# A change to a kernel

A Trainium2 kernel in raw Bass. Each change is traced through the code before it is run; then its result is given, and at the end why.

## The inputs

From the reference program:

~~~python
kernel_name = 'mk_conv_preact_d2_conv_nchw192_r2_4ca40f'
~~~

The reference program's inputs, by name, type and shape:

~~~text
x: float32 [4, 96, 128, 128]
L0_conv_ln_w: float32 [96]
L0_conv_ln_b: float32 [96]
L0_conv_q_w: float32 [96, 96]
L0_conv_q_dw: float32 [96, 1, 3, 3]
L0_conv_kv_w: float32 [48, 96]
L0_conv_kv_dw: float32 [48, 1, 3, 3]
L0_conv_proj_w: float32 [96, 96]
L0_conv_temperature: float32 [8, 1, 1]
L1_conv_w1: float32 [96, 96, 1, 1]
L1_conv_w3: float32 [96, 96, 3, 3]
L1_conv_w5: float32 [96, 96, 5, 5]
L1_conv_wd: float32 [96, 96, 3, 3]
L1_conv_wf: float32 [96, 384, 1, 1]
~~~

## The kernel

This version passes the check below. Parts that the changes do not touch are left out, as marked.

~~~python
from contextlib import ExitStack
import concourse.bass as bass
from concourse import mybir
def build_program(nc, x, ln_w, ln_b, q_w, q_dw, kv_w, kv_dw, proj_w, temperature, w1, w3, w5, wd, wf, out):
    f32, f16, i32 = mybir.dt.float32, mybir.dt.float16, mybir.dt.int32
    ALU = mybir.AluOpType
    ACT = mybir.ActivationFunctionType
    AX = mybir.AxisListType
    B, C, H, W = x.shape
    P = 128
    HEADS, GROUPS = 8, 32
    CG = C // GROUPS
    KV = kv_w.shape[0]
    KC = KV // 2
    HD = C // HEADS
    CO = C + KV
    QK = C + KC
    PX = H * W
    EPS = 1e-5
    BANK = 512
    AR = BANK // W
    AT = H // AR
    AD = 4
    NP = CO + C
    DC = 6
    DK = CO // DC
    DM = 3 * DC
    BW = 129
    GR = 8
    GS = H // GR
    VP = 32
    SR = 8
    SS = H // SR
    SI = SR + 4
    WP = W + 4
    TAPS = 25
    XP = 2
    XL = SR * W // BANK
    YSCALE = 64.0
    WTOP = 4096.0
    KIND_TAPS = (2, 3, 3)
    KIND_AT = (0, 2, 5)
    TERMS = (((1, None), (3, None)), ((0, None), (2, 1), (4, 3)), ((0, 1), (2, 3), (4, None)))
    FOLD = [t for kind in TERMS for t in kind]
    HR = SR // 2
    HC = W // 2
# ... lines 47 to 58 left out
    TWO_ROWS = [(0, True), (2, True), (4, False), (5, True), (7, False)]
    LOWS = {}
    for rk, ck in MEM:
        if ck == 0:
            LOWS[rk, ck] = [(rt, 0, P, k) for k, (rt, _) in enumerate(TWO_ROWS)
# ... lines 64 to 67 left out
    NLOW = len(TWO_ROWS) + 16
    ctx = ExitStack()
    with ctx:
        def sb(name, shape, dt=f32):
            return ctx.enter_context(nc.sbuf_tensor(name, shape, dt))
        START = 4
        counted = []
        def sem(name):
            counted.append(ctx.enter_context(nc.semaphore(name)))
            return counted[-1]
        def plain_sem(name):
            return ctx.enter_context(nc.semaphore(name))
# ... lines 80 to 88 stand in the diff
        ident = sb("ident", [P, P])
        center = sb("center", [C, C])
        gmean = sb("gmean", [C, C])
        pT = sb("pT", [C, C])
        cbias = sb("cbias", [P, CO])
        stats = sb("stats", [C, AT, 6])
        small = sb("small", [P, 64])
        edge = sb("edge", [C, 4, SS])
        emask = sb("emask", [C, 2, SS])
        vr = sb("vr", [P, AD, AR])
        sd = sb("sd", [P, AD, AR])
# ... lines 100 to 111 stand in the diff
        vs = work[:, 6040:6040 + 2 * GR * VP].rearrange("p (i r c) -> p i r c", i=2, r=GR)
        Qf = Q[:, :, :].rearrange("p c h -> p (c h)")
        halfs = lambda k: Qf[:, k * HALF:(k + 1) * HALF].bitcast(f16)
        hi = [halfs(i) for i in range(2)]
# ... lines 116 to 118 left out
        y2 = Qf[0:C, 7 * HALF:7 * HALF + SI * WP].rearrange("p (r w) -> p r w", w=WP)
        rsum = Qf[0:C, 7 * HALF + SI * WP:7 * HALF + (SI + ROWS[0]) * WP].rearrange("p (r w) -> p r w", w=WP)
        assert 7 * HALF + (SI + ROWS[0]) * WP <= CO * H
        csum = work[0:C, 0:SI * COLS[0]].rearrange("p (r w) -> p r w", w=COLS[0])
        rcsum = work[0:C, SI * COLS[0]:(SI + ROWS[0]) * COLS[0]].rearrange("p (r w) -> p r w", w=COLS[0])
        ob = work[0:C, 1920:1920 + SR * W]
        mid = [work[0:C, 4000 + i * OUTS:4000 + (i + 1) * OUTS] for i in range(3)]
# ... lines 126 to 130 left out
        def plain_views(t):
            grid = y2.rearrange("p (k s) (j c) -> p c s k j", s=2, c=2)
            return [(both(t[0:C], 1 + c), grid[:, c]) for c in range(2)]
        def sum_views(t):
            grid = rsum.rearrange("p k (j c) -> p c k j", c=2)
            return [(part_view(t[0:C], (0, 1 + c)), grid[:, c]) for c in range(2)] + \
                   [(both(t[0:C], 0), csum.rearrange("p (k s) j -> p s k j", s=2)), (part_view(t[0:C], (0, 0)), rcsum)]
        raw5 = Qf[0:C, 0:2400]
        raw3 = Qf[0:C, 2400:2400 + 864]
        rawd = Qf[0:C, 3264:3264 + 864]
# ... lines 141 to 150 stand in the diff
        wT = Qf[0:C, 9000:9000 + CO]
        wTs = Qf[0:C, 9150:9150 + CO]
        lnbb = Qf[0:C, 9300:9300 + P]
        res = Qf[:, 9500:9500 + 3 * 43].rearrange("p (k i) -> p k i", k=3)
        onesr = Qf[0:1, 9700:9700 + P]
# ... lines 156 to 169 stand in the diff
        s_y1 = sem("normed_tile")
        s_pa = sem("projected_tile")
        s_sq = sem("squared_tile")
        s_vr = sem("variance_sum")
        s_sd = sem("deviation_of_tile")
        s_rr = sem("rstd_of_tile")
        s_sqrt = sem("square_roots")
        s_pq = sem("scaled_tile")
        s_q = sem("stored_tile")
        s_T = sem("band_matrices")
        s_dw = sem("depthwise_chunk")
        s_qd = sem("stored_chunk")
        s_S = pair("gram_strip")
        s_vs = pair("value_strip")
        s_g = pair("gram_products")
        s_vt = pair("value_transposed")
# ... lines 186 to 192 stand in the diff
        s_h = sem("high_parts")
        s_l = sem("low_parts")
        s_ext = pair("parts_placed")
        EXT = 8 * 16
        NPLACES = 24
        s_cv = sem("convolved_part")
        s_m0 = sem("shared_part_copied")
        s_mid = sem("partial_outputs")
        s_res = sem("residual_added")
        s_out = sem("output_written")
# ... lines 203 to 213 stand in the diff
                self.s, self.base, self.n = s, base, 0
            def done(self, ins):
                ins.then_inc(self.s, 1)
                self.n += 1
            def value(self):
                return self.base + self.n
        @block.sync
        def _(sync):
            loads = [
# ... lines 223 to 230 left out
                (col(TEMP), bass.AP(tensor=temperature.tensor, offset=0, ap=[[1, HEADS], [0, HD], [1, 1]])),
                (rawdw[:, 0:3 * C, :].rearrange("p m d -> p (m d)"),
                 bass.AP(tensor=q_dw.tensor, offset=0, ap=[[0, P], [1, 9 * C]])),
                (rawdw[:, 3 * C:3 * CO, :].rearrange("p m d -> p (m d)"),
                 bass.AP(tensor=kv_dw.tensor, offset=0, ap=[[0, P], [1, 9 * KV]])),
            ]
            for s_ in counted:
                sync.sem_inc(s_, START)
# ... lines 239 to 251 stand in the diff
                    for ct in range(2):
                        q = 2 * row + ct
                        places.append((wp[32 * q:32 * q + 32, k, :], wh[64:C, rt + row, ct, :]))
            for ck in (1, 2):
                for q in range(3):
                    at = len(TWO_ROWS) + 8 * (ck - 1)
                    places.append((wp[32 * q:32 * q + 32, at:at + 8, :], wh[64:C, :, KIND_AT[ck] + q, :]))
            for dst, src in places:
                sync.dma_start(dst, src).then_inc(s_wt, 16)
            assert len(places) == NPLACES
            def place_low(b, m, i):
                sync.wait_ge(s_h, (b * SS + m) * 6 + 6 + START)
                sync.dma_start(hi2[i][0:C, 0:PART_END], hi[i][0:C, 0:PART_END]).then_inc(s_ext[i], 16)
                sync.wait_ge(s_l, (b * SS + m) * 6 + 6 + START)
# ... lines 266 to 269 left out
                for dst, channel, shift, start, end in copies:
                    sync.dma_start(dst[:, start:end], low[channel:channel + 32, start + shift:end + shift]).then_inc(s_ext[i], 16)
            with sync.Fori(0, B) as b:
                place_low(b, 0, 0)
                place_low(b, 1, 1)
                for m in range(SS):
                    i = m % 2
# ... lines 277 to 283 stand in the diff
                    if m < SS - 2:
                        place_low(b, m + 2, i)
            sync.wait_ge(s_out, B * SS * 16 + START)
        @block.gpsimd
        def _(pool):
            n = [0]
            def link(ins):
                n[0] += 1
                ins.then_inc(s_pool0, 1)
                pool.wait_ge(s_pool0, n[0])
# ... lines 294 to 296 left out
            link(pool.memset(center[:], -1.0 / C))
            link(pool.affine_select(out=center[:], in_=center[:], compare_op=ALU.not_equal, fill=1.0 - 1.0 / C, base=0,
# ... lines 299 to 310 left out
            link(pool.memset(res, 0.0))
            link(pool.affine_select(out=res, in_=res, compare_op=ALU.not_equal, fill=1.0, base=0,
# ... lines 313 to 320 left out
            link(pool.memset(emask[:, 0, 0:1], 0.0))
            link(pool.memset(emask[:, 1, SS - 1:SS], 0.0))
            link(pool.memset(onesr, 1.0))
            link(pool.memset(X[:, 0:XP * W], 0.0))
# ... lines 325 to 336 stand in the diff
        @block.tensor
        def _(pe):
            setup = Steps(s_pt)
            mm, tr = nc.tensor.matmul, nc.tensor.transpose
            idc = ident[0:C, 0:C]
            pe.wait_ge(s_w, NLOADS * 16)
            pe.wait_ge(s_pool0, NPOOL)
            setup.done(tr(ps[0:C, 0, 0:C], qw, idc))
            setup.done(tr(ps[0:C, 0, C:CO], kvw, ident[0:KV, 0:KV]))
# ... lines 346 to 356 stand in the diff
                    terms.append((k3[:, :, (dy - 1) * 3 + dx - 1], 1))
                if dy % 2 == 0 and dx % 2 == 0:
                    terms.append((kd[:, :, dy // 2 * 3 + dx // 2], 3))
                if t == TAPS // 2:
                    terms.append((raw1, 0))
                for m, (w, br) in enumerate(terms):
                    last = mm(ps[0:C, (4 + t // 5) % 8, t % 5 * C:(t % 5 + 1) * C], w, wfT[:, br, :],
                              start=m == 0, stop=m == len(terms) - 1)
                if t % 5 == 4:
# ... lines 366 to 374 stand in the diff
                pe.wait_ge(s_st, first + N_VG + START)
                st.done(mm(ps[0:C, 7, 0:1], gmean[:], col(VG), start=True, stop=True))
            with pe.Fori(0, B) as b:
                st = Steps(s_pst, b * NPST)
                group_means(st, b * NST)
                with pe.Fori(0, AT // AD) as t4:
                    for i in range(AD):
                        n = b * AT + t4 * AD + i
                        pe.wait_ge(s_y1, n + 1 + START)
                        pe.wait_ge(s_pq, n + 1 - AD + START)
                        for r in range(AR):
                            last = mm(ps[:, 2 * i + r // 2, r % 2 * 256:r % 2 * 256 + NP], y1[:, i, r * W:(r + 1) * W],
                                      proj[:], start=True, stop=True)
                        last.then_inc(s_pa, 1)
                with pe.Fori(0, DK // 2) as k2:
                    for i in range(2):
                        n = b * DK + k2 * 2 + i
                        pe.wait_ge(s_q, (b + 1) * AT + START)
                        pe.wait_ge(s_T, n + 1 + START)
                        pe.wait_ge(s_qd, n - 1 + START)
                        for c in range(DC):
                            o = ps[:, 4 + 2 * i + c // 3, c % 3 * H:(c % 3 + 1) * H]
                            src = Q[:, bass.ds((k2 * 2 + i) * DC + c, 1), :].rearrange("p o h -> p (o h)")
                            mm(o, T[:, i, 3 * c + 1, 0:W], src, start=True, stop=False)
                            mm(o[:, 1:H], T[:, i, 3 * c, 0:W], src[:, 0:H - 1], start=False, stop=False)
                            last = mm(o[:, 0:H - 1], T[:, i, 3 * c + 2, 0:W], src[:, 1:H], start=False, stop=True)
                        last.then_inc(s_dw, 1)
                def gram(g2, first):
                    for i in range(2):
                        n = b * (GS // 2) + g2
# ... lines 405 to 408 left out
                        last.then_inc(s_g[i], 1)
# ... lines 410 to 416 left out
                with pe.Fori(1, GS // 2) as g2:
                    gram(g2, False)
                pe.wait_ge(s_st, b * NST + N_SCALED + START)
                st.done(tr(ps[0:QK, 3, 0:QK], att[0:QK, P:P + QK], ident[0:QK, 0:QK]))
                pe.wait_ge(s_st, b * NST + N_ATT + START)
                st.done(mm(ps[:, 3, 0:C], att[0:C, 3 * P:4 * P], pT[:], start=True, stop=True))
                with pe.Fori(0, AT // 2) as t2:
                    for i in range(2):
                        for j in range(2):
                            pe.wait_ge(s_vc[j], (b + 1) * (GS // 2) + START)
                        pe.wait_ge(s_st, b * NST + N_MBLK + START)
                        pe.wait_ge(s_x1[i], b * (AT // 2) + t2 + START)
                        for j in range(AR):
# ... lines 430 to 436 stand in the diff
                        m = b * SS + m2 * 2 + i
                        for q, part in enumerate(TIME):
                            rk, ck = part
# ... lines 440 to 442 left out
                            for r_ in range(KIND_TAPS[rk]):
                                for c_ in range(KIND_TAPS[ck]):
                                    rt, ct = KIND_AT[rk] + r_, KIND_AT[ck] + c_
                                    steps.append((wh[:, rt, ct, :], window(h, r_, c_)))
                                    steps.append((wl[:, rt, ct, :], window(h2, r_, c_)))
# ... lines 448 to 453 stand in the diff
                            elif q == 1:
                                pe.wait_ge(s_mid, m * SV + START)
                            elif q == 8:
                                pe.wait_ge(s_mid, m * SV + 2 + START)
                            for k, (w, src) in enumerate(steps):
                                last = mm(ps[0:C, PSBANK[part], 0:OUTS], w, src, start=k == 0, stop=k == len(steps) - 1)
                            last.then_inc(s_cv, 1)
# ... lines 461 to 466 stand in the diff
            with act.Fori(0, B) as b:
                deviation(b * NPST + 2)
                act.wait_ge(s_st, b * NST + N_AFF + START)
                def normed(t, i):
                    act.wait_ge(s_pa, b * AT + t + 1 - AD + START)
                    act.activation(y1[:, i, :], X[:, bass.ds(t * BANK + XP * W, BANK)], ACT.Identity,
                                   bias=col(SBI), scale=col(SA)).then_inc(s_y1, 1)
                def squares(t, i):
                    act.wait_ge(s_pa, b * AT + t + 1 + START)
                    act.wait_ge(s_vr, b * AT + t - 1 + START)
                    act.activation(sq[:, i % 2], ps[:, 2 * i:2 * i + 2, :].rearrange("p b (r c) -> p (b r) c", r=2)[:, :, CO:NP],
                                   ACT.Square, scale=float(C) ** -0.5).then_inc(s_sq, 1)
                def deviations(t, i):
                    act.wait_ge(s_vr, b * AT + t + 1 + START)
                    act.activation(sd[:, i, :], vr[:, i, :], ACT.Sqrt, bias=epsc[:]).then_inc(s_sd, 1)
                with act.Fori(0, 1) as t4:
                    for i in range(AD):
                        normed(t4 * AD + i, i)
                with act.Fori(0, AT // AD - 1) as t4:
# ... lines 486 to 489 left out
                for i in range(AD):
                    squares(AT - AD + i, i)
                    deviations(AT - AD + i, i)
                with act.Fori(0, DK // 2) as k2:
                    for i in range(2):
                        act.wait_ge(s_dw, b * DK + k2 * 2 + i + 1 + START)
                        act.activation(Q[:, bass.ds((k2 * 2 + i) * DC, DC), :].rearrange("p (k c) h -> p k (c h)", k=2),
                                       ps[:, 4 + 2 * i:6 + 2 * i, 0:3 * H], ACT.Copy).then_inc(s_qd, 1)
                act.wait_ge(s_qd, (b + 1) * DK + START)
                with act.Fori(0, GS // 2) as g2:
                    n = b * (GS // 2) + g2
                    for i in range(2):
                        act.wait_ge(s_vt[i], n + START)
                        act.activation(vs[:, i, :, 0:KC], Q[:, QK:CO, bass.ds((g2 * 2 + i) * GR, GR)].rearrange("p c r -> p r c"),
                                       ACT.Copy).then_inc(s_vs[i], 1)
                    for i in range(2):
                        act.wait_ge(s_vt[i], n + 1 + START)
                        act.activation(vT[:, bass.ds((g2 * 2 + i) * 2 * P, 2 * P)], ps[:, 1 + i, 0:2 * P], ACT.Copy).then_inc(s_vc[i], 1)
                act.wait_ge(s_st, b * NST + N_DIAG + START)
                act.activation(col(DIAG, QK), col(DIAG, QK), ACT.Sqrt).then_inc(s_sqrt, 1)
# ... lines 510 to 515 stand in the diff
                    n = b * SS + m
                    act.wait_ge(s_sum, n * 2 + START)
                    act.wait_ge(s_l, n * 6 + START)
                    for lo_, hi_, bias, scale in ((0, 2, edge[:, 1, bass.ds(m, 1)], edge[:, 0, bass.ds(m, 1)]),
                                                  (2, SI - 2, col(SBI), col(SA)),
                                                  (SI - 2, SI, edge[:, 3, bass.ds(m, 1)], edge[:, 2, bass.ds(m, 1)])):
                        act.activation(y2[:, lo_:hi_, 2:2 + W],
                                       X[:, bass.ds(m * SR * W + lo_ * W, (hi_ - lo_) * W)].rearrange("p (r w) -> p r w", w=W),
                                       ACT.Identity, bias=bias, scale=scale).then_inc(s_y2, 1)
# ... lines 525 to 527 left out
                    for dst, src in plain_views(hi[i]):
                        act.activation(dst, src, ACT.Copy).then_inc(s_h, 1)
                    act.wait_ge(s_sum, n * 2 + 2 + START)
                    for dst, src in sum_views(hi[i]):
                        act.activation(dst, src, ACT.Copy).then_inc(s_h, 1)
                def shared(m, q, dst):
                    act.wait_ge(s_cv, (b * SS + m) * 9 + q + 1 + START)
                    act.wait_ge(s_mid, (b * SS + m) * SV + START)
                    act.activation(dst, ps[0:C, PSBANK[TIME[q]], 0:OUTS], ACT.Copy, scale=col(OSC)).then_inc(s_m0, 1)
                prepare(0, 0, False)
                prepare(1, 1, False)
                with act.Fori(0, SS // 2 - 1) as m2:
# ... lines 540 to 542 left out
                for i in range(2):
                    shared(SS - 2 + i, 0, mid[0])
        @block.vector
        def _(dve):
            v = nc.vector
            setup = Steps(s_dv)
            def link(steps, ins):
                steps.done(ins)
                dve.wait_ge(steps.s, steps.value())
            dve.wait_ge(s_w, NLOADS * 16)
# ... lines 553 to 608 stand in the diff
                link(st, v.bn_aggr(small[0:C, MEAN:MEAN + 2], stats[:].rearrange("p t s -> p (t s)")))
                dve.wait_ge(s_pst, pst + 1 + START)
                link(st, v.tensor_copy(col(MG), ps[0:C, 7, 0:1]))
                link(st, v.tensor_tensor(col(DEV), col(MEAN), col(MG), ALU.subtract))
                link(st, v.scalar_tensor_tensor(col(VG), col(DEV), col(DEV), col(VAR), ALU.mult, ALU.add))
                dve.wait_ge(s_sqrt, root + START)
# ... lines 615 to 631 stand in the diff
                def scaled(t, i):
                    n = b * AT + t
                    dve.wait_ge(s_sd, n + 1 + START)
                    v.reciprocal(rr[:, i, :], sd[:, i, :]).then_inc(s_rr, 1)
                    dve.wait_ge(s_rr, n + 1 + START)
                    dve.wait_ge(s_q, n - 1 + START)
                    v.tensor_tensor(pq[:, i % 2], ps[:, 2 * i:2 * i + 2, :].rearrange("p b (r c) -> p (b r) c", r=2)[:, :, 0:CO],
                                    rr[:, i, :].unsqueeze(2).broadcast_to([P, AR, CO]), ALU.mult).then_inc(s_pq, 1)
                variances(0, 0)
                with dve.Fori(0, AT // AD - 1) as t4:
# ... lines 642 to 644 left out
                for i in range(AD):
                    if i < AD - 1:
                        variances(AT - AD + i + 1, i + 1)
                    scaled(AT - AD + i, i)
                with dve.Fori(0, DK // 2) as k2:
                    for i in range(2):
                        dve.wait_ge(s_dw, b * DK + k2 * 2 + i - 1 + START)
                        dve.wait_ge(s_out, b * SS * 16 + START)
                        taps = V[:, :, bass.ds((k2 * 2 + i) * DM, DM)].rearrange("p j m -> p m j").unsqueeze(2)
                        mask = band[:].rearrange("p (i j) -> p i j", j=3).unsqueeze(1)
                        v.tensor_tensor(T[:, i].rearrange("p m (i j) -> p m i j", j=3),
                                        taps.broadcast_to([P, DM, BW // 3, 3]), mask.broadcast_to([P, DM, BW // 3, 3]),
                                        ALU.mult).then_inc(s_T, 1)
                dve.wait_ge(s_qd, (b + 1) * DK + START)
                v.memset(vs[:, :, :, KC:VP], 0.0)
                with dve.Fori(0, GS // 2) as g2:
# ... lines 661 to 670 stand in the diff
                link(st, v.tensor_scalar(col(DIAG, QK), col(DIAG, QK), 1e-24, None, ALU.max))
                dve.wait_ge(s_sqrt, b * 3 + 2 + START)
                link(st, v.reciprocal(col(RN, QK), col(DIAG, QK)))
                link(st, v.tensor_scalar(att[0:QK, P:P + QK], att[0:QK, 0:QK], col(RN, QK), None, ALU.mult))
                dve.wait_ge(s_pst, b * NPST + 3 + START)
                logits = att[0:C, 2 * P:2 * P + KC]
                link(st, v.tensor_scalar(logits, ps[0:C, 3, C:QK], col(RN), col(TEMP), ALU.mult, ALU.mult))
                link(st, v.tensor_tensor(logits, logits, amask[:], ALU.add))
                link(st, v.tensor_reduce(col(NMX), logits, AX.X, ALU.max, negate=True))
                dve.wait_ge(s_exp, b + 1 + START)
                link(st, v.reciprocal(col(RDEN), col(DEN)))
                link(st, v.tensor_scalar(att[0:C, 3 * P:4 * P].rearrange("p (j c) -> p j c", j=4)[:, :, 0:KC],
                                         att[0:C, 2 * P + 32:2 * P + 32 + KC].unsqueeze(1).broadcast_to([C, 4, KC]),
                                         col(RDEN), None, ALU.mult))
                dve.wait_ge(s_pst, b * NPST + 4 + START)
                for j in range(AR):
                    st.done(v.tensor_copy(mblk[VP * j:VP * (j + 1), j, :], ps[VP * j:VP * (j + 1), 3, 0:C]))
                with dve.Fori(0, AT // 2) as t2:
                    n = b * (AT // 2) + t2
                    for i in range(2):
# ... lines 691 to 701 stand in the diff
                for k in range(4):
                    st.done(v.tensor_scalar(edge[:, k, :], emask[:, k // 2, :], col(SA if k % 2 == 0 else SBI), None, ALU.mult))
                assert st.n == NST, st.n
                def sums(m):
                    n = b * SS + m
                    dve.wait_ge(s_y2, n * 3 + 3 + START)
                    dve.wait_ge(s_h, n * 6 + START)
                    v.tensor_tensor(rsum, y2[:, 1:SI - 1:2, :], y2[:, 2:SI:2, :], ALU.add).then_inc(s_rs, 1)
                    v.tensor_tensor(csum, y2[:, :, 1:WP - 1:2], y2[:, :, 2:WP:2], ALU.add).then_inc(s_sum, 1)
                    dve.wait_ge(s_rs, n + 1 + START)
                    v.tensor_tensor(rcsum, rsum[:, :, 1:WP - 1:2], rsum[:, :, 2:WP:2], ALU.add).then_inc(s_sum, 1)
                def lows(m, i, m2):
                    n = b * SS + m
                    dve.wait_ge(s_ext[1 - i], (b * (SS // 2) + m2) * EXT + START)
                    dve.wait_ge(s_sum, n * 2 + 2 + START)
                    views = zip(plain_views(low) + sum_views(low), plain_views(hi[i]) + sum_views(hi[i]))
                    for k, ((dst, src), (high, _)) in enumerate(views):
                        dve.wait_ge(s_h, n * 6 + k + 1 + START)
                        v.tensor_tensor(dst, src, high, ALU.subtract).then_inc(s_l, 1)
                def partial(m):
                    n = b * SS + m
# ... lines 723 to 725 left out
                    for c in range(2):
                        dve.wait_ge(s_cv, n * 9 + 2 + c + START)
                        v.scalar_tensor_tensor(mid[1 + c], bank(1 + c), col(OSC), mid[0], ALU.mult, ALU.add).then_inc(s_mid, 1)
                    dve.wait_ge(s_mid, n * SV + 2 + START)
                    dve.wait_ge(s_out, n * 16 + START)
                    for s_ in range(2):
                        dve.wait_ge(s_cv, n * 9 + 4 + s_ + START)
                        for c in range(2):
                            v.scalar_tensor_tensor(quarter[:, s_, c], bank(3 + s_).rearrange("p (k j) -> p k j", j=HC), col(OSC),
                                                   mid[1 + c].rearrange("p (k j) -> p k j", j=HC),
                                                   ALU.mult, ALU.add).then_inc(s_mid, 1)
                def final(m):
                    n = b * SS + m
                    quarter = ob.rearrange("p (k s j c) -> p s c k j", s=2, j=HC, c=2)
                    dve.wait_ge(s_res, n + 1 + START)
                    for s_ in range(2):
                        for c in range(2):
                            q = 5 + 2 * s_ + c
                            dve.wait_ge(s_cv, n * 9 + q + 1 + START)
                            v.scalar_tensor_tensor(quarter[:, s_, c], ps[0:C, PSBANK[TIME[q]], 0:OUTS].rearrange("p (k j) -> p k j", j=HC),
# ... lines 746 to 752 stand in the diff
                        m = m2 * 2 + i
                        partial(m)
                        sums(m + 2)
                        if not (first and i == 0):
# ... lines 757 to 764 left out
                with dve.Fori(1, SS // 2 - 1) as m2:
                    unit_pair(m2, False)
                for i in range(2):
                    m = SS - 2 + i
                    partial(m)
                    next_statistics(m - 1, 1 - i, SS // 2 - 1 + i)
                    final(m)
                next_statistics(SS - 1, 1, SS // 2)
# ... lines 773 to 790 left out
~~~

## The check

Each version is built for the chip and then run in the instruction-level simulator with its race detector on. The run must end, and the outputs must be finite and agree with the reference within bounds. A version can fail by a data race, a semaphore race, a deadlock, NaN or inf, wrong values, a read of memory that it has not written, or a refusal by the build. The simulator fills memory that was never written with NaN and refuses most reads of bytes that still belong to an earlier tile. The race detector takes semaphore waits and drains, with what follows from them, as order. Queue order serves between TensorE's matmuls and transposes, except in the row-tile case below; on another engine it does not order a compute instruction's write after an earlier compute instruction's read, whatever the distance. It also counts as data races, when nothing orders them, two engines on one PSUM bank and 32-partition quadrant, reads included; two matmuls from different row tiles of one tiling mode into one bank and quadrant; and two Pool instructions in which different Q7 cores both read or both write the same 16 partitions, the cores being counted from each operand's start partition. A wait on an engine's compute instruction covers its earlier compute instructions. Most reads of SBUF or PSUM bytes last written under another tensor's name are refused, padding included.

## Change 1, to the kernel above

~~~diff
--- before.py
+++ after.py
@@ -80,9 +80,14 @@
         X = sb("X", [C, (H + 2 * XP) * W])
         Q = sb("Q", [P, CO, H])
         work = sb("work", [P, 6592])
-        wh = sb("wh", [P, 8, 8, C], f16)
-        wl = sb("wl", [P, 8, 8, C], f16)
-        wp = sb("wp", [P, NLOW, C], f16)
+        W16 = sb("W16", [P, (2 * 64 + NLOW) * C], f16)
+        taps16 = lambda k: W16[:, k * 64 * C:(k + 1) * 64 * C].rearrange("p (r x c) -> p r x c", r=8, x=8)
+        wh = taps16(0)
+        wl = taps16(1)
+        wp = W16[:, 2 * 64 * C:].rearrange("p (n c) -> p n c", c=C)
+        W32 = W16[0:C].bitcast(f32)
+        FOLDED_AT = (2 * 64 + NLOW) * C // 2 - 5 * 5 * C
+        folded = W32[:, FOLDED_AT:].rearrange("p (y n) -> p y n", y=5)
         proj = sb("proj", [C, NP])
         V = sb("V", [P, 3, 3 * CO])
         band = sb("band", [P, BW])
@@ -100,12 +105,14 @@
         rr = sb("rr", [P, AD, AR])
         epsc = sb("epsc", [P, 1])
         amask = sb("amask", [C, KC])
+        tsums = sb("tsums", [C, 4, AT // 2])
         ps = ctx.enter_context(nc.psum_tensor("ps", [P, 8, BANK], f32))
         sq = work[:, 0:2 * AR * C].rearrange("p (i r c) -> p i r c", i=2, r=AR)
         pq = work[:, 768:768 + 2 * AR * CO].rearrange("p (i r c) -> p i r c", i=2, r=AR)
         y1 = work[0:C, 4000:4000 + AD * BANK].rearrange("p (i n) -> p i n", i=AD)
         att = work[:, 0:4 * P]
         mblk = work[:, 4 * P:4 * P + 4 * C].rearrange("p (j c) -> p j c", j=4)
+        junk = [work[0:C, a:a + BANK] for a in (900, 900 + BANK)]
         T = work[:, 1940:1940 + 2 * DM * BW].rearrange("p (i m x) -> p i m x", i=2, m=DM)
         vT = work[:, 1940:1940 + AT * P]
         S = work[:, 0:2 * GR * QK].rearrange("p (i r c) -> p i r c", i=2, r=GR)
@@ -141,10 +148,10 @@
         raw1 = Qf[0:C, 4128:4128 + 96]
         rawf = Qf[0:C, 4224:4224 + 384]
         wfT = Qf[0:C, 4608:4608 + 384].rearrange("p (b c) -> p b c", b=4)
-        folded = Qf[0:C, 4992:4992 + 2400]
         rawdw = Qf[:, 7392:7392 + 9 * CO].rearrange("p (m d) -> p m d", d=3)
-        rfold = Qf[0:C, 9900:9900 + 8 * 5 * C].rearrange("p (r x c) -> p r x c", r=8, x=5)
-        fast = Qf[0:C, 0:64 * C].rearrange("p (r x c) -> p r x c", r=8, x=8)
+        turned = Qf[:, 5000:5000 + 3 * CO]
+        rdiff = work[0:C, 0:4 * 5 * C].rearrange("p (k x c) -> p k x c", k=4, x=5)
+        fastrow = [W32[:, a:a + 8 * C].rearrange("p (x c) -> p x c", x=8) for a in (3 * 4 * C, 64 * C)]
         qw = Qf[0:C, 8700:8700 + 96]
         kvw = Qf[0:KV, 8796:8796 + 96]
         pw = Qf[0:C, 8892:8892 + 96]
@@ -156,14 +163,20 @@
         def col(i, n=C):
             return small[0:n, i:i + 1]
         LNW, LNB, TEMP, MEAN, VAR, MG, DEV, VG, RSTD, SA, SBI, AMAX, POW, WSC, OSC, DIAG, RN, NMX, DEN, RDEN, RES0 = range(21)
-        RT, GMAX = 24, 25
+        GMAX, FMAX = 25, 26
         def pair(name):
             return [sem(name + "0"), sem(name + "1")]
         s_w = plain_sem("weights_loaded")
+        UG = 4
+        s_first = [plain_sem("first_rows_loaded%d" % k) for k in range(SS // UG)]
         s_x = pair("rows_loaded")
         s_pool0 = plain_sem("constants_made")
         s_pt = plain_sem("setup_products")
         s_dv = plain_sem("setup_vector_steps")
+        s_fold = plain_sem("setup_scalar_steps")
+        s_fmax = plain_sem("largest_folded_weights")
+        s_V = plain_sem("depthwise_taps_turned")
+        s_split = plain_sem("weight_split_steps")
         s_st = sem("image_vector_steps")
         s_pst = sem("image_products")
         s_exp = sem("softmax_exponentials")
@@ -186,7 +199,8 @@
         s_vc = pair("value_copied")
         s_o = pair("attention_tile")
         s_x1 = pair("x1_tile")
-        s_bn = sem("x1_statistics")
+        s_bn = sem("tile_statistics")
+        s_xs = sem("x1_tile_sums")
         s_y2 = sem("normed_rows")
         s_rs = sem("row_sums")
         s_sum = sem("all_sums")
@@ -203,11 +217,15 @@
         SV = 10
         s_wt = plain_sem("weights_placed")
         NLOADS = 13
-        N_AMAX, N_SPLIT = 30, 40
+        N_RES, N_AMAX, N_GMAX, N_WSC = 7, 8, 10, 14
+        N_COPIES = 4
+        N_TURNED = 3 * (3 + 2)
+        N_SPLIT = 4 + 8 * (8 + 2) + 1
         NPOOL = 22
         N_MEAN, N_VG, N_AFF = 1, 4, 7
         N_DIAG, N_SCALED, N_NMX, N_ATT, N_MBLK = (N_AFF + k for k in (4, 6, 9, 11, 15))
-        NST, NPST = N_MBLK + N_AFF + 4, 6
+        N_TILES = N_MBLK + 5
+        NST, NPST = N_TILES + N_AFF + 4, 6
         block = ctx.enter_context(nc.Block())
         class Steps:
             def __init__(self, s, base=0):
@@ -239,13 +257,13 @@
             for dst, src in loads:
                 sync.dma_start(dst, src).then_inc(s_w, 16)
             assert len(loads) == NLOADS
-            def load_rows(image, m):
+            def load_rows(image, m, loaded):
                 sync.dma_start(X[:, bass.ds(m * SR * W + XP * W, SR * W)] if not isinstance(m, int) else
                                X[:, (m * SR + XP) * W:((m + 1) * SR + XP) * W],
-                               x[image, :, m * SR:(m + 1) * SR, :].rearrange("o c h w -> (o c) (h w)")).then_inc(s_x[m % 2], 16)
+                               x[image, :, m * SR:(m + 1) * SR, :].rearrange("o c h w -> (o c) (h w)")).then_inc(loaded, 16)
             for m in range(SS):
-                load_rows(slice(0, 1), m)
-            sync.wait_ge(s_dv, N_SPLIT)
+                load_rows(slice(0, 1), m, s_first[m // UG])
+            sync.wait_ge(s_split, N_SPLIT)
             places = [(wh[C:P], wh[0:32]), (wl[C:P], wh[32:64])]
             for k, (rt, second) in enumerate(TWO_ROWS):
                 for row in range(1 + second):
@@ -277,7 +295,7 @@
                     with sync.If(b < B - 1):
                         sync.wait_ge(s_res, b * SS + m + 1 + START)
                         sync.wait_ge(s_y2, (b * SS + min(m + 1, SS - 1) + 1) * 3 + START)
-                        load_rows(bass.ds((b + 1) % B, 1), m)
+                        load_rows(bass.ds((b + 1) % B, 1), m, s_x[i])
                     sync.wait_ge(s_mid, (b * SS + m + 1) * SV + START)
                     sync.dma_start(out[bass.ds(b, 1), :, m * SR:(m + 1) * SR, :].rearrange("o c h w -> (o c) (h w)"),
                                    ob).then_inc(s_out, 16)
@@ -325,12 +343,56 @@
             link(pool.memset(X[:, (XP + H) * W:], 0.0))
             link(pool.memset(epsc[:], EPS))
             assert n[0] == NPOOL
+            pool.wait_ge(s_w, NLOADS * 16)
+            pool.wait_ge(s_dv, N_RES)
+            turning = Steps(s_V)
+            for j in range(3):
+                for d in range(3):
+                    at = RES0 + (d + j - 1) % 3
+                    turn = small[:, at:at + 1]
+                    product = turned if d else V[:, j, :]
+                    turning.done(pool.tensor_scalar(product, rawdw[:, :, d], turn, None, ALU.mult))
+                    pool.wait_ge(s_V, turning.value())
+                    if d:
+                        turning.done(pool.tensor_tensor(V[:, j, :], V[:, j, :], turned, ALU.add))
+                        pool.wait_ge(s_V, turning.value())
+            assert turning.n == N_TURNED
+            def split_weights():
+                split = Steps(s_split)
+                def step(ins):
+                    split.done(ins)
+                    pool.wait_ge(s_split, split.value())
+                pool.wait_ge(s_fold, N_COPIES + 5)
+                rows = {}
+                for t, (plus, minus) in enumerate(FOLD):
+                    if minus is None:
+                        rows[t] = folded[:, plus].rearrange("p (x c) -> p x c", x=5)
+                for k, t in enumerate(t for t in range(8) if t not in rows):
+                    plus, minus = FOLD[t]
+                    rows[t] = rdiff[:, k]
+                    step(pool.tensor_tensor(rdiff[:, k].rearrange("p x c -> p (x c)"), folded[:, plus], folded[:, minus],
+                                            ALU.subtract))
+                plain = [t for t in range(8) if FOLD[t][1] is None]
+                for k, t in enumerate(plain + [t for t in range(8) if t not in plain]):
+                    fast = fastrow[k // 4]
+                    for ct, (plus, minus) in enumerate(FOLD):
+                        if minus is None:
+                            step(pool.tensor_copy(fast[:, ct], rows[t][:, plus]))
+                        else:
+                            step(pool.tensor_tensor(fast[:, ct], rows[t][:, plus], rows[t][:, minus], ALU.subtract))
+                    step(pool.tensor_copy(wh[0:C, t], fast))
+                    step(pool.tensor_tensor(wl[0:C, t], fast, wh[0:C, t], ALU.subtract))
+                step(pool.memset(wp.rearrange("p n c -> p (n c)"), 0.0))
+                assert split.n == N_SPLIT
             with pool.Fori(0, B) as b:
                 with pool.Fori(0, AT // 2) as t2:
                     for i in range(2):
                         pool.wait_ge(s_pq, b * AT + t2 * 2 + i + 1 + START)
                         pool.tensor_tensor(Q[:, :, bass.ds((t2 * 2 + i) * AR, AR)].rearrange("p c r -> p r c"), pq[:, i],
                                            cbias[:].unsqueeze(1).broadcast_to([P, AR, CO]), ALU.add).then_inc(s_q, 1)
+                with pool.If(b < 1):
+                    pool.wait_ge(s_q, AT + START)
+                    split_weights()
                 with pool.Fori(0, SS) as m:
                     pool.wait_ge(s_mid, (b * SS + m) * SV + 6 + START)
                     pool.tensor_tensor(ob, ob, X[:, bass.ds(m * SR * W + XP * W, SR * W)], ALU.add).then_inc(s_res, 1)
@@ -346,11 +408,13 @@
             setup.done(tr(ps[0:C, 0, CO:NP], pw, idc))
             for k in range(4):
                 setup.done(tr(ps[0:C, 1, k * C:(k + 1) * C], rawf[:, k * C:(k + 1) * C], idc))
-            pe.wait_ge(s_dv, 5)
+            pe.wait_ge(s_dv, 4)
             setup.done(mm(ps[0:C, 2, 0:CO], center[:], wTs, start=True, stop=True))
             setup.done(mm(ps[:, 3, 0:CO], lnbb, wT, start=True, stop=True))
             k3, k5, kd = (a.rearrange("m (c t) -> m c t", c=C) for a in (raw3, raw5, rawd))
             for t in range(TAPS):
+                if t == 20:
+                    pe.wait_ge(s_fold, 1)
                 dy, dx = divmod(t, 5)
                 terms = [(k5[:, :, t], 2)]
                 if 1 <= dy <= 3 and 1 <= dx <= 3:
@@ -366,9 +430,10 @@
                     setup.done(last)
             pe.wait_ge(s_dv, N_AMAX)
             setup.done(tr(ps[0:1, 1, 0:C], col(AMAX), idc))
-            pe.wait_ge(s_dv, N_AMAX + 2)
+            pe.wait_ge(s_dv, N_GMAX)
+            pe.wait_ge(s_fold, N_COPIES)
             setup.done(mm(ps[0:C, 2, 0:1], onesr[0:1, 0:C], small[0:1, GMAX:GMAX + 1], start=True, stop=True))
-            pe.wait_ge(s_wt, NPLACES * 16)
+            pe.wait_ge(s_fold, N_COPIES + 5)
             def group_means(st, first):
                 pe.wait_ge(s_st, first + N_MEAN + START)
                 st.done(mm(ps[0:C, 7, 0:1], gmean[:], col(MEAN), start=True, stop=True))
@@ -430,7 +495,7 @@
                             last = mm(ps[0:C, 5 + i, j * W:(j + 1) * W], mblk[:, j, :],
                                       vT[:, bass.ds((t2 * 2 + i) * P, P)], start=True, stop=True)
                         last.then_inc(s_o[i], 1)
-                group_means(st, b * NST + N_MBLK)
+                group_means(st, b * NST + N_TILES)
                 assert st.n == NPST
                 with pe.Fori(0, SS // 2) as m2:
                     for i in range(2):
@@ -448,6 +513,7 @@
                             for rt, ct, rows, k in LOWS[part]:
                                 steps.append((wp[0:rows, k, :], window(l[0:rows], rt - KIND_AT[rk], ct - KIND_AT[ck])))
                             if q == 0:
+                                pe.wait_ge(s_wt, NPLACES * 16)
                                 pe.wait_ge(s_h, m * 6 + 6 + START)
                                 pe.wait_ge(s_ext[i], (b * (SS // 2) + m2 + 1) * EXT + START)
                                 pe.wait_ge(s_m0, m + START)
@@ -461,6 +527,16 @@
         @block.scalar
         def _(act):
             act.wait_ge(s_pool0, NPOOL)
+            act.wait_ge(s_pt, 7)
+            act.wait_ge(s_dv, 1)
+            act.activation(pT[:], ps[0:C, 0, CO:NP], ACT.Copy).then_inc(s_fold, 1)
+            act.activation(proj[:, CO:NP], center[:], ACT.Copy).then_inc(s_fold, 1)
+            act.wait_ge(s_pt, 9)
+            act.activation(proj[:, 0:CO], ps[0:C, 2, 0:CO], ACT.Copy).then_inc(s_fold, 1)
+            act.activation(cbias[:], ps[:, 3, 0:CO], ACT.Copy).then_inc(s_fold, 1)
+            act.wait_ge(s_dv, N_WSC)
+            for k in range(5):
+                act.activation(folded[:, k], ps[0:C, (4 + k) % 8, 0:5 * C], ACT.Copy, scale=col(WSC)).then_inc(s_fold, 1)
             def deviation(products):
                 act.wait_ge(s_pst, products + START)
                 act.activation(col(RSTD), ps[0:C, 7, 0:1], ACT.Sqrt, bias=epsc[0:C]).then_inc(s_sqrt, 1)
@@ -510,6 +586,13 @@
                 act.wait_ge(s_st, b * NST + N_NMX + START)
                 act.activation(att[0:C, 2 * P + 32:2 * P + 32 + KC], att[0:C, 2 * P:2 * P + KC], ACT.Exp, bias=col(NMX),
                                accum_out=col(DEN)).then_inc(s_exp, 1)
+                with act.Fori(0, AT // 2) as t2:
+                    act.wait_ge(s_x1[0], b * (AT // 2) + t2 + 1 + START)
+                    xt = X[:, bass.ds(t2 * 2 * BANK + XP * W, BANK)]
+                    act.activation(junk[0], xt, ACT.Copy, scale=1.0 / BANK,
+                                   accum_out=tsums[:, 0, bass.ds(t2, 1)]).then_inc(s_xs, 1)
+                    act.activation(junk[1], xt, ACT.Square, bias=col(MEAN), scale=-1.0,
+                                   accum_out=tsums[:, 1, bass.ds(t2, 1)]).then_inc(s_xs, 1)
                 deviation(b * NPST + 6)
                 act.wait_ge(s_st, (b + 1) * NST + START)
                 def prepare(m, i, gate):
@@ -553,56 +636,39 @@
             dve.wait_ge(s_pool0, NPOOL)
             dve.wait_ge(s_pt, 7)
             link(setup, v.tensor_copy(wT, ps[0:C, 0, 0:CO]))
-            link(setup, v.tensor_copy(pT[:], ps[0:C, 0, CO:NP]))
             link(setup, v.tensor_copy(wfT.rearrange("p b c -> p (b c)"), ps[0:C, 1, 0:4 * C]))
             link(setup, v.tensor_scalar(wTs, wT, col(LNW), None, ALU.mult))
             link(setup, v.tensor_scalar(lnbb, ident[0:C, :], 0.0, col(LNB), ALU.mult, ALU.add))
-            dve.wait_ge(s_pt, 9)
-            link(setup, v.tensor_copy(proj[:, 0:CO], ps[0:C, 2, 0:CO]))
-            link(setup, v.tensor_copy(proj[:, CO:NP], center[:]))
-            link(setup, v.tensor_copy(cbias[:], ps[:, 3, 0:CO]))
+            for k in range(3):
+                link(setup, v.tensor_reduce(small[:, RES0 + k:RES0 + k + 1], res[:, k, :], AX.X, ALU.add))
+            assert setup.n == N_RES
+            def statistics(m):
+                for k in range(XL):
+                    v.bn_stats(stats[:, bass.ds(m * XL + k, 1), :].rearrange("p o s -> p (o s)"),
+                               X[:, bass.ds((m * XL + k) * BANK + XP * W, BANK)]).then_inc(s_bn, 1)
+            for k, loaded in enumerate(s_first):
+                dve.wait_ge(loaded, UG * 16)
+                with dve.Fori(k * UG, (k + 1) * UG) as m:
+                    statistics(m)
+            dve.wait_ge(s_pt, 14)
             for k in range(5):
-                dve.wait_ge(s_pt, 10 + k)
-                link(setup, v.tensor_copy(folded[:, k * 5 * C:(k + 1) * 5 * C], ps[0:C, (4 + k) % 8, 0:5 * C]))
-            grid = folded.rearrange("p (y x c) -> p y (x c)", y=5, x=5)
-            for t, (plus, minus) in enumerate(FOLD):
-                dst = rfold[:, t].rearrange("p x c -> p (x c)")
-                if minus is None:
-                    link(setup, v.tensor_copy(dst, grid[:, plus]))
-                else:
-                    link(setup, v.tensor_tensor(dst, grid[:, plus], grid[:, minus], ALU.subtract))
-            for t, (plus, minus) in enumerate(FOLD):
-                if minus is None:
-                    link(setup, v.tensor_copy(fast[:, :, t], rfold[:, :, plus]))
-                else:
-                    link(setup, v.tensor_tensor(fast[:, :, t], rfold[:, :, plus], rfold[:, :, minus], ALU.subtract))
-            fastf = fast.rearrange("p r x c -> p (r x c)")
-            link(setup, v.tensor_reduce(col(AMAX), fastf, AX.X, ALU.max, apply_absolute_value=True))
+                v.tensor_reduce(small[0:C, FMAX + k:FMAX + k + 1], ps[0:C, (4 + k) % 8, 0:5 * C], AX.X, ALU.max,
+                                apply_absolute_value=True).then_inc(s_fmax, 1)
+            dve.wait_ge(s_fmax, 5)
+            link(setup, v.tensor_reduce(col(AMAX), small[0:C, FMAX:FMAX + 5], AX.X, ALU.max))
             assert setup.n == N_AMAX
             dve.wait_ge(s_pt, 15)
             link(setup, v.tensor_reduce(small[0:1, GMAX:GMAX + 1], ps[0:1, 1, 0:C], AX.X, ALU.max))
             link(setup, v.tensor_scalar(small[0:1, GMAX:GMAX + 1], small[0:1, GMAX:GMAX + 1], 1e-30, None, ALU.max))
+            assert setup.n == N_GMAX
             dve.wait_ge(s_pt, 16)
             link(setup, v.tensor_copy(col(AMAX), ps[0:C, 2, 0:1]))
             link(setup, v.tensor_scalar(col(POW).bitcast(i32), col(AMAX).bitcast(i32), 0x7F800000, None, ALU.bitwise_and))
             link(setup, v.reciprocal(col(WSC), col(POW)))
             link(setup, v.tensor_scalar(col(WSC), col(WSC), WTOP, None, ALU.mult))
+            assert setup.n == N_WSC
             link(setup, v.tensor_scalar(col(OSC), col(POW), 1.0 / (WTOP * YSCALE), None, ALU.mult))
-            whf, wlf = (a[0:C].rearrange("p r x c -> p (r x c)") for a in (wh, wl))
-            link(setup, v.memset(wp[:].rearrange("p n c -> p (n c)"), 0.0))
-            link(setup, v.tensor_scalar(whf, fastf, col(WSC), None, ALU.mult))
-            link(setup, v.scalar_tensor_tensor(wlf, fastf, col(WSC), whf, ALU.mult, ALU.subtract))
-            assert setup.n == N_SPLIT
-            for k in range(3):
-                link(setup, v.tensor_reduce(small[:, RES0 + k:RES0 + k + 1], res[:, k, :], AX.X, ALU.add))
-            for j in range(3):
-                for d in range(3):
-                    r = RES0 + (d + j - 1) % 3
-                    if d == 0:
-                        link(setup, v.tensor_scalar(V[:, j, :], rawdw[:, :, d], small[:, r:r + 1], None, ALU.mult))
-                    else:
-                        link(setup, v.scalar_tensor_tensor(V[:, j, :], rawdw[:, :, d], small[:, r:r + 1], V[:, j, :],
-                                                           ALU.mult, ALU.add))
+            dve.wait_ge(s_V, N_TURNED)
             def affine(st, pst, root, tiles, scale):
                 dve.wait_ge(s_bn, tiles + START)
                 v.memset(col(MG), 0.0)
@@ -615,17 +681,9 @@
                 link(st, v.reciprocal(col(RSTD), col(RSTD)))
                 link(st, v.tensor_scalar(col(SA), col(RSTD), scale, None, ALU.mult))
                 st.done(v.scalar_tensor_tensor(col(SBI), col(MG), -1.0, col(SA), ALU.mult, ALU.mult))
-            def statistics(m):
-                for k in range(XL):
-                    v.bn_stats(stats[:, bass.ds(m * XL + k, 1), :].rearrange("p o s -> p (o s)"),
-                               X[:, bass.ds((m * XL + k) * BANK + XP * W, BANK)]).then_inc(s_bn, 1)
-            for i in range(2):
-                dve.wait_ge(s_x[i], SS // 2 * 16 + START)
-            with dve.Fori(0, SS) as m:
-                statistics(m)
             with dve.Fori(0, B) as b:
                 st = Steps(s_st, b * NST + START)
-                affine(st, b * NPST, b * 3 + 1, b * 2 * AT + AT, 1.0)
+                affine(st, b * NPST, b * 3 + 1, b * 3 * AT // 2 + AT, 1.0)
                 def variances(t, i):
                     dve.wait_ge(s_sq, b * AT + t + 1 + START)
                     v.tensor_reduce(vr[:, i, :], sq[:, i % 2], AX.X, ALU.add).then_inc(s_vr, 1)
@@ -661,10 +719,10 @@
                     for i in range(2):
                         dve.wait_ge(s_g[i], b * (GS // 2) + g2 + START)
                         v.tensor_copy(S[:, i], Q[:, 0:QK, bass.ds((g2 * 2 + i) * GR, GR)].rearrange("p c r -> p r c")).then_inc(s_S[i], 1)
-                for i in range(2):
-                    dve.wait_ge(s_g[i], (b + 1) * (GS // 2) + START)
+                dve.wait_ge(s_g[0], (b + 1) * (GS // 2) + START)
                 v.memset(att[:, 3 * P:4 * P], 0.0)
                 v.memset(mblk, 0.0)
+                dve.wait_ge(s_g[1], (b + 1) * (GS // 2) + START)
                 link(st, v.tensor_copy(att[0:QK, 0:QK], ps[0:QK, 0, 0:QK]))
                 link(st, v.tensor_tensor(att[0:QK, P:P + QK], att[0:QK, 0:QK], ident[0:QK, 0:QK], ALU.mult))
                 link(st, v.tensor_reduce(col(DIAG, QK), att[0:QK, P:P + QK], AX.X, ALU.add))
@@ -691,11 +749,18 @@
                         xt = X[:, bass.ds((t2 * 2 + i) * BANK + XP * W, BANK)]
                         dve.wait_ge(s_o[i], n + 1 + START)
                         v.tensor_tensor(xt, ps[0:C, 5 + i, :], xt, ALU.add).then_inc(s_x1[i], 1)
-                    for i in range(2):
-                        xt = X[:, bass.ds((t2 * 2 + i) * BANK + XP * W, BANK)]
-                        dve.wait_ge(s_x1[i], n + 1 + START)
-                        v.bn_stats(stats[:, bass.ds(t2 * 2 + i, 1), :].rearrange("p o s -> p (o s)"), xt).then_inc(s_bn, 1)
-                affine(st, b * NPST + 4, b * 3 + 3, (b + 1) * 2 * AT, YSCALE)
+                    dve.wait_ge(s_x1[1], n + 1 + START)
+                    v.bn_stats(stats[:, bass.ds(t2 * 2 + 1, 1), :].rearrange("p o s -> p (o s)"), xt).then_inc(s_bn, 1)
+                even = stats[:].rearrange("p (t s) (h f) -> p s f t h", s=2, h=2)[:, 0]
+                twice = lambda a: a.unsqueeze(2).broadcast_to([C, AT // 2, 2])
+                dve.wait_ge(s_xs, (b + 1) * AT + START)
+                v.memset(col(MG), 0.0)
+                link(st, v.tensor_copy(even[:, 1], twice(tsums[:, 0])))
+                link(st, v.tensor_scalar(tsums[:, 2], tsums[:, 0], col(MEAN), None, ALU.subtract))
+                link(st, v.scalar_tensor_tensor(tsums[:, 3], tsums[:, 2], -float(BANK), tsums[:, 2], ALU.mult, ALU.mult))
+                link(st, v.tensor_tensor(tsums[:, 3], tsums[:, 3], tsums[:, 1], ALU.add))
+                link(st, v.tensor_scalar(even[:, 2], twice(tsums[:, 3]), 0.5, None, ALU.mult))
+                affine(st, b * NPST + 4, b * 3 + 3, (b + 1) * 3 * AT // 2, YSCALE)
                 v.memset(y2[:, :, 0:2], 0.0)
                 v.memset(y2[:, :, 2 + W:WP], 0.0)
                 dve.wait_ge(s_st, st.value())
@@ -746,7 +811,7 @@
                                                    col(OSC), quarter[:, s_, c], ALU.mult, ALU.add).then_inc(s_mid, 1)
                 def next_statistics(m, i, count):
                     with dve.If(b < B - 1):
-                        dve.wait_ge(s_x[i], ((b + 1) * (SS // 2) + count) * 16 + START)
+                        dve.wait_ge(s_x[i], (b * (SS // 2) + count) * 16 + START)
                         statistics(m)
                 def unit_pair(m2, first):
                     for i in range(2):
~~~

### Trace

1. The diff, hunk by hunk.
- `W16` replaces `wh`, `wl` and `wp`, which become views of it. `W32` is an f32 view of partitions 0 to 95, and `folded` is its tail.
- `tsums` and `junk` (`work[0:C, 900:1924]`) are added.
- `folded`, `rfold` and `fast` leave `Qf`. `turned` is at `Qf[:, 5000:]`, `rdiff` is at `work[0:C, 0:4*5*C]`, and `fastrow` is two pieces of `W32`.
- New semaphores are `s_first`, `s_fold`, `s_fmax`, `s_V`, `s_split` and `s_xs`. Step constants change.
- Sync: the first rows are counted on `s_first`, and weight placing waits on `s_split`.
- Pool: it builds `V`, and `split_weights` runs inside `If(b < 1)` after the first image's `s_q`.
- PE: waits move to `s_fold`, and `s_wt` is awaited at the first convolution part.
- Act: setup copies, scaled `folded`, and sums for even tiles.
- DVE: setup shortened, first statistics moved earlier, even-tile statistics assembled from `tsums`, and `s_g` waits split.

2. Shapes. `wh[C:P]` receives 32 partitions, so C=96. `raw5` is 25*96, which agrees. NP is CO+C. The check on `rawdw` (`7392 + 9*CO` up to `8700`) and `wT` to `wTs` (150 apart) fit KV=48: CO=144, KC=24, QK=120. `T[..., 0:W]` with BW=129 gives W=128, so AR=4. `src` has H columns shifted by one over a 128-row band, and H=128 gives AT=32, SS=16, GS=16; CO=144 gives DK=24.

3. `W16` has (128+21)*96 = 14304 f16 columns, or 7152 f32. `FOLDED_AT` is 7152-2400 = 4752. In f16 columns, `wh` is 0..6144, `wl` is 6144..12288, `wp` is 12288..14304, and `folded` is 9504..14304. Does the split overwrite `folded` before reading it? The plain rows t = 0, 1, 2, 7 use folded rows 1, 3, 0, 4 and go through `fastrow[0]` (f16 2304..3840, `wh` rows 3 and 4). They write `wl` rows 0, 1, 2, 7. Row 7 is f32 5760..6144, folded offsets 1008..1392, inside folded row 2 (960..1440). Row 2 was already consumed by the `rdiff` subtractions. Rows 3 to 6 then use `rdiff` and `fastrow[1]` in `wp`, when `folded` is dead. The final memset of `wp` comes last, and every step is chained by `pool.wait_ge(s_split, split.value())`. The layout holds.

4. Counts. `s_dv`: four links, three reductions = 7 (`N_RES`), AMAX 8, GMAX 10, WSC 14. `s_pt`: 7, 9, 14, 15, 16. `s_fold`: four copies and five folded rows. `s_split`: 4 + 80 + 1 = 85. `N_TURNED`: 3*(3+2) = 15. All match.

5. PSUM banks in setup. Act reads bank 0 after `s_dv` 1, which is DVE's `wT` copy. PE rewrites bank 0 at t=20 after `s_fold` 1, and its earlier `s_dv` 4 covers DVE. Bank 2 is rewritten after `N_COPIES`. Banks 4 to 7 and 0 are read by DVE before `N_AMAX`, and by Act only after `N_WSC`; PE goes on after `N_COPIES + 5`. No clash appears.

6. `turned` occupies 5000..5432, clear of `wfT` (ends 4992) and `rawdw`. Pool's products are chained on `s_V`, and DVE awaits `N_TURNED` before using `V`.

7. The even-tile sums: Act waits `s_x1[0]` and reads `MEAN`, which DVE rewrites only in the second `affine`, after `s_xs`. `bn_stats` now makes 32 increments of `s_bn` initially, then 16 + 32 per image: 48 = 3*AT/2, as the `affine` arguments say. `junk` ends at 1924, below `vT` at 1940, and starts past `mblk` at 896.

8. `rdiff` covers `work[0:96, 0:1920]`. Who else uses those columns? `sq` is 0..768 and `pq` is 768..1920. Pool enters the split after `pool.wait_ge(s_q, AT + START)`. That follows the last `pq` read, and the last `pq` write lies behind `s_sd`, hence behind the last `sq` reduction. The earlier users are therefore finished.

9. The later user is `S = work[:, 0:2 * GR * QK]`, that is 2*8*120 = 1920 columns: exactly the same bytes on partitions 0 to 95. DVE writes it with `v.tensor_copy(S[:, i], Q[:, 0:QK, ...])`. Is that write behind the split? For b=0, g2=0 the waits are `dve.wait_ge(s_qd, (b + 1) * DK + START)` and `dve.wait_ge(s_g[i], START)`. The second is met by the initial value 4.

10. Follow `s_qd` back. Act increments it after `s_dw`; PE increments `s_dw` after `pe.wait_ge(s_q, (b + 1) * AT + START)` and `s_T`. Pool's 32nd `s_q` increment precedes `split_weights`. So `s_q` starts both the depthwise chain and the split, and the two then run side by side with no join.

11. Could another route join them? `s_split` is a new name. Its waits are Pool's own and `sync.wait_ge(s_split, N_SPLIT)`. Sync then raises `s_wt`, which PE awaits only at `q == 0` of the convolution, after the gram products. Pool's next increment that others see is `s_res`, later still. Omitted lines are untouched by the change, so they cannot name `s_split`. Thus DVE's `S` copy is unordered against Pool's `rdiff` writes and its reads for k = 4..7. The Trainium skill states that engines run independently and synchronise only through semaphores, so a long depthwise phase is no order.

12. The same bytes are also written by `v.memset(att[:, 3 * P:4 * P], 0.0)` and `v.memset(mblk, 0.0)`, again with no wait on `s_split`.

13. The finding is an unordered write/write and read/write between Pool and DVE in image 0. It exists on every schedule as missing order, whether or not the accesses overlap in time. Values may well come out right, since 24 depthwise chunks probably outlast the 85 small Pool steps, but the detector judges order. Nothing above fails earlier. The forecast is a data race on `work` columns 0..1920.

Verdict before the run: it fails with a data race (chance of passing: 10 in 100).

### Result

The version failed with a data race.

~~~text
RaceCondition: Single-core race (core 0)
WRITE(work) without proper synchronization with prior op READ(work) which is Pool instruction #124, but this WRITE is only synchronized with Pool instructions through #74.
Prior Instruction I-1205 :  PL TensorTensor wait:S[weight_split_steps]>=49 out=[dt.float32@W16_set+6624:[[7152, 96], [1, 96]]] in=[dt.float32@work_set:[[6592, 96], [1, 96]], dt.float32@work_set+96:[[6592, 96], [1, 96]]] op=AluOpType.subtract  update:S[weight_split_steps]++1
Current Instruction I-3287 : DVE TensorCopy out=[dt.float32@work_set:[[6592, 128], [1, 960]]] in=[dt.float32@Q_set:R[DVE_tmp_3294][[18432, 128], [1, 8], [128, 120]]]  update:S[gram_strip0]++1
~~~

## Trying a fix

Steps 9 to 11 found this fault. Pool #124 is split step 50, reading `rdiff` at `work` columns 0 and 96; DVE I-3287 writes `S[:, 0]` there, covered only through #74, before the split. DVE must await all 85 steps, which also covers step 12's memsets.

~~~diff
--- before.py
+++ after.py
@@ -716,4 +716,5 @@
                 dve.wait_ge(s_qd, (b + 1) * DK + START)
                 v.memset(vs[:, :, :, KC:VP], 0.0)
+                dve.wait_ge(s_split, N_SPLIT)
                 with dve.Fori(0, GS // 2) as g2:
                     for i in range(2):
~~~

The wait puts the `S` copies, both memsets and every later user reached through DVE behind the whole split. `s_split` is never raised after 85, so later images pass it and no increment can race with it. The split needs only `s_fold` and the first image's `s_q`, neither of which depends on this DVE point, so no cycle arises. The remaining risk is a second fault, perhaps in the `tsums` statistics, that the first one hid. Chance of passing: 85 in 100.

The patched version failed with a data race.

~~~text
RaceCondition: Single-core race (core 0)
WRITE(work) without proper synchronization with prior op WRITE(work) which is Activation instruction #165, but this WRITE is only synchronized with Activation instructions through #164.
Prior Instruction I-2542 : ACT Activation out=[dt.float32@work_set+900:[[6592, 96], [1, 512]], dt.float32@tsums_set:R[Activation_tmp_2540][[64, 96], [1, 1]]] in=[dt.float32@X_set:R[Activation_tmp_2536][[16896, 96], [1, 512]], 0, 0.001953125, 0] func=ActivationFunctionType.Copy  update:S[x1_tile_sums]++1
Current Instruction I-2542 : ACT Activation out=[dt.float32@work_set+900:[[6592, 96], [1, 512]], dt.float32@tsums_set:R[Activation_tmp_2540][[64, 96], [1, 1]]] in=[dt.float32@X_set:R[Activation_tmp_2536][[16896, 96], [1, 512]], 0, 0.001953125, 0] func=ActivationFunctionType.Copy  update:S[x1_tile_sums]++1
~~~

### A second try, on top of the first

The first fault is gone: the Pool read no longer appears, and a race in the new tile sums, which it hid, now shows. Prior and current are one looped instruction, I-2542: the Copy activation writes 512 columns from `work` column 900, which is `junk[0]`. Each pass of `act.Fori(0, AT // 2)` rewrites that buffer. The only wait in the loop is on `s_x1[0]`, DVE's count, so Act instruction #165, the earlier Copy, is not covered; order reaches only #164. The change added this loop. `junk[1]` at 1412 has the same slip with the Square. Each pass adds two to `s_xs`, and an image adds 32, or AT. A pass must first await `b * AT + t2 * 2 + START`, which covers both earlier writes. More buffers would cost space; one wait suffices.

~~~diff
--- before.py
+++ after.py
@@ -588,4 +588,5 @@
                                accum_out=col(DEN)).then_inc(s_exp, 1)
                 with act.Fori(0, AT // 2) as t2:
+                    act.wait_ge(s_xs, b * AT + t2 * 2 + START)
                     act.wait_ge(s_x1[0], b * (AT // 2) + t2 + 1 + START)
                     xt = X[:, bass.ds(t2 * 2 * BANK + XP * W, BANK)]
~~~

At entry to each pass `s_xs` is owed exactly two increments per finished pass, so the wait is met by Act's own completed work and cannot deadlock. Later increments follow the wait, and DVE's total of `(b + 1) * AT` is unchanged. `tsums` columns differ per pass, and its reuse in the next image lies behind DVE's `s_x1`. What remains is a further hidden fault, in the assembled statistics or their values. Chance of passing: 85 in 100.

The patched version passed the check.

The runs confirm that both waits together pass the check; the `s_xs` wait was not tested alone, and the patched version was not run on a chip. The first wait cures the race on `rdiff`. The second gives the order that the check asks for, but no printed line reads `junk` and `tsums` has its own column per pass, so no value rests on it: on a chip the order of these writes would change no result. "DVE must await all 85 steps" is false: the last `rdiff` read is step 82. "A pass must first await `b * AT + t2 * 2 + START`" is too strict as well: the Copy needs only the previous Copy, a count lower by one. The other three steps, and making each Copy follow the previous pass's Square, are order beyond what the shared bytes need.

## Why change 1 failed

The rule, from the Trainium skill, is that engines run independently and synchronise only through semaphores: a start shared through `s_q` orders nothing that follows it. Before the change the split ran in DVE's own setup, out of `Qf` and without `rdiff`, so DVE's own chained waits put it before `S`. A chip could overwrite `rdiff` and corrupt the weights; that overlap was not run.

The second fault has its own rule, the check's: order within Act comes from waits and drains, and a wait on another engine's count covers Act's earlier write to a reused buffer only if that count is itself ordered after the write. DVE's `s_x1[0]` count is not ordered after the previous pass's Copy.

The trace in hindsight. The forecast was right. Steps 8 to 11 decided it: `rdiff` and `S` share columns 0 to 1919, and the depthwise chain and the split have no join before the gram strips.

One point was missed, and the first try's run showed it: Act rewrites `junk[0]` on every `t2` pass with no wait for its own earlier write. Step 7 checked where `junk` lies, not that order. The fault comes after the gram strips, so it has no bearing on the first race, which hid it. The patched version orders `junk[1]` too, by the same wait.

Recounted: 14304 f16 columns make 7152 f32, the row length in the message, and the 85 split steps, the 15 turning steps and QK=120 agree with the code and the printed shape.

The result settles step 11's doubt about another route, and its reasoning about left-out lines is sound, since `s_split` is new. Step 12's memsets come after the added wait on DVE, so the patched version orders them as well. Step 13's remark that the values may come out right is a guess about timing, not run.

To carry over. When setup work moves to another engine inside the main loop and borrows scratch there, find the next writer of those bytes and check that its wait comes after the last use of them by the moved work, not just after the semaphore that started it. For a scratch buffer rewritten in a loop, check also that each write is ordered after the previous one, by a wait or an explicit drain or by what follows from one, even on the same engine; in this check, among compute instructions, queue order serves only between TensorE's matmuls and transposes, except between different row tiles of one tiling mode into one bank and quadrant.
